# A change to a kernel

A Trainium2 kernel in raw Bass. Each change is traced through the code before it is run; then its result is given, and at the end why.

## The inputs

The reference program's inputs, by name, type and shape:

~~~text
x: float32 [64, 128, 128]
ctx_512: float32 [64, 77, 64]
L0_attn_W_in: float32 [512, 128]
L0_attn_b_in: float32 [512]
L0_attn_W_x: float32 [40, 256]
L0_attn_b_x: float32 [40]
L0_attn_W_dt: float32 [256, 8]
L0_attn_b_dt: float32 [256]
L0_attn_A_log: float32 [256, 16]
L0_attn_D: float32 [256]
L0_attn_W_out: float32 [128, 256]
L0_attn_b_out: float32 [128]
L0_xattn_ln1_g: float32 [128]
L0_xattn_ln1_b: float32 [128]
L0_xattn_ln2_g: float32 [128]
L0_xattn_ln2_b: float32 [128]
L0_xattn_a1_wq: float32 [16, 128, 32]
L0_xattn_a1_wk: float32 [16, 128, 32]
L0_xattn_a1_wv: float32 [16, 128, 32]
L0_xattn_a1_li1_w: float32 [512, 128]
L0_xattn_a1_li1_b: float32 [128]
L0_xattn_a1_lnx_g: float32 [128]
L0_xattn_a1_lnx_b: float32 [128]
L0_xattn_a1_lny_g: float32 [128]
L0_xattn_a1_lny_b: float32 [128]
L0_xattn_a1_ln3_g: float32 [128]
L0_xattn_a1_ln3_b: float32 [128]
L0_xattn_a1_li2_w: float32 [128, 512]
L0_xattn_a1_li2_b: float32 [512]
L0_xattn_a1_li3_w: float32 [512, 128]
L0_xattn_a1_li3_b: float32 [128]
L0_xattn_a2_wq: float32 [16, 128, 32]
L0_xattn_a2_wk: float32 [16, 64, 32]
L0_xattn_a2_wv: float32 [16, 64, 32]
L0_xattn_a2_li1_w: float32 [512, 128]
L0_xattn_a2_li1_b: float32 [128]
L0_xattn_a2_lnx_g: float32 [128]
L0_xattn_a2_lnx_b: float32 [128]
L0_xattn_a2_lny_g: float32 [64]
L0_xattn_a2_lny_b: float32 [64]
L0_xattn_a2_ln3_g: float32 [128]
L0_xattn_a2_ln3_b: float32 [128]
L0_xattn_a2_li2_w: float32 [128, 512]
L0_xattn_a2_li2_b: float32 [512]
L0_xattn_a2_li3_w: float32 [512, 128]
L0_xattn_a2_li3_b: float32 [128]
L0_ffn_W_r: float32 [128, 128]
L0_ffn_W_k: float32 [128, 128]
L0_ffn_W_v: float32 [128, 128]
L0_ffn_mu_r: float32 [128]
L0_ffn_mu_k: float32 [128]
L1_attn_q1_w: float32 [128, 128]
L1_attn_k1_w: float32 [128, 128]
L1_attn_k2_w: float32 [128, 128]
L1_attn_gw_w: float32 [1, 8]
L1_attn_sw_w: float32 [1, 8]
L1_attn_c_proj_w: float32 [128, 128]
L1_xattn_Wq: float32 [128, 128]
L1_xattn_bq: float32 [128]
L1_xattn_Wk: float32 [64, 128]
L1_xattn_bk: float32 [128]
L1_xattn_Wv: float32 [64, 128]
L1_xattn_bv: float32 [128]
L1_xattn_Wo: float32 [128, 128]
L1_xattn_bo: float32 [128]
L1_ffn_centroids: float32 [8, 128]
L1_ffn_gamma: float32 [8, 128]
L1_ffn_beta: float32 [8, 128]
L1_ffn_W1: float32 [8, 512, 128]
L1_ffn_b1: float32 [8, 512]
L1_ffn_W2: float32 [8, 128, 512]
L1_ffn_b2: float32 [8, 128]
~~~

## The kernel

This version passes the check below. Parts that the changes do not touch are left out, as marked.

~~~python
from contextlib import ExitStack
import numpy as np
import concourse.bass as bass
from concourse import mybir
F32 = mybir.dt.float32
BF16 = mybir.dt.bfloat16
I32 = mybir.dt.int32
U32 = mybir.dt.uint32
ALU = mybir.AluOpType
ACT = mybir.ActivationFunctionType
AX = mybir.AxisListType
T = 128
C = 128
P = 128
GROUP = 4
GT = GROUP * T
# ... lines 17 to 30 left out
    for _ in range(times):
        pe.matmul(bank[:, :].rearrange("p (a t) -> p a t", a=4), ident, bcast(ident, 1, 4))
class Phase:
# ... lines 34 to 38 left out
    def sb(self, name, shape, dt=F32):
        return self.stack.enter_context(self.nc.sbuf_tensor(f"{self.name}_{name}", shape, dt))
    def bank(self, name):
        return self.stack.enter_context(self.nc.psum_tensor(f"{self.name}_{name}", [P, 512], F32))
    def sem(self, name):
        s = self.nc.alloc_semaphore(name=f"{self.name}_{name}")
        self.sems.append(s)
        return s
# ... lines 47 to 51 left out
        self.nc.clear_and_free_semaphores(self.sems)
        self.nc.all_engine_barrier()
class Weights:
    def __init__(self):
        self.at, self.n, self.parts = {}, 0, []
    def add(self, name, a):
        a = np.asarray(a)
        assert a.ndim == 2 and a.shape[0] <= P
        self.at[name] = (self.n, a.shape)
        self.parts.append(a)
        self.n += a.shape[1]
    def packed(self):
        out = np.zeros((P, self.n), np.float32)
        for (at, shape), a in zip(self.at.values(), self.parts):
            out[: shape[0], at : at + shape[1]] = a
        return out
    def view(self, tile, name):
        at, (rows, cols) = self.at[name]
        return tile[0:rows, at : at + cols]
def row_stats(dve, src, stats, mv, done, base, mark):
    for b in range(GROUP):
        dve.bn_stats(stats[:, b, :], src(b)).then_inc(done, 1)
    dve.wait_ge(done, base + GROUP)
    dve.sem_inc(mark, 1)
    for b in range(GROUP):
        dve.bn_aggr(mv[:, b, :], stats[:, b, :]).then_inc(done, 1)
def inv_std(pool, power, mv, rstd, done, base):
    pool.tensor_scalar(rstd, mv[:, :, 1], EPS, None, ALU.add).then_inc(done, 1)
    pool.wait_ge(done, base + 1)
    pool.tensor_tensor(rstd, rstd, power, ALU.pow).then_inc(done, 1)
def normalise(dve, dst, src, mv, rstd):
    for b in range(GROUP):
        op = dve.tensor_scalar(dst(b), src(b), mv[:, b, 0:1], rstd[:, b:b + 1], ALU.subtract, ALU.mult)
    return op
def ssm_phase(nc, env, name, wd, w):
    X, XB, XC, NG = env["X"], env["XB"], env["XC"], env["NG"]
    N = 16
    U = 8
    UNIT = 4 * GT
    QUADS = 4 * NG
# ... lines 92 to 98 stand in the diff
        V = lambda k: w.view(wt, k)
        ident, w_in, b_in, w_x, b_x, w_dt, a_log, d_skip, w_out, bor, block32 = (V(k) for k in (
            "ident", "w_in", "b_in", "w_x", "b_x", "w_dt", "a_log", "d_skip", "w_out", "bor", "block32"))
        RX = w_x.shape[1] // 2
        STEP = slice(32, 41)
        INPUT = slice(64, 80)
        xT = ph.sb("xT", [P, 2, GT])
        xi = ph.sb("xi", [P, 2, 2, GT])
        zs = ph.sb("zs", [P, 2, 2, GT])
        dbc = ph.sb("dbc", [80, GT])
        Bt = ph.sb("Bt", [P, GROUP * N])
        spl = ph.sb("spl", [P, 2, GT])
        delta = ph.sb("delta", [P, 2, 2, GT])
        dx = ph.sb("dx", [P, 2, GT])
        dxT = ph.sb("dxT", [P, 2, 2, GROUP, P])
        nega = ph.sb("nega", [P, 2 * N])
        skip = ph.sb("skip", [P, 2, P])
        dA = ph.sb("dA", [P, 2, UNIT])
        yg = ph.sb("yg", [P, 2, GT])
        xr = ph.sb("xr", [P, GROUP, C])
        r = ph.sb("r", [P, GROUP, C])
        stats = ph.sb("stats", [P, GROUP, 6])
        mv = ph.sb("mv", [P, GROUP, 2])
        rstd = ph.sb("rstd", [P, GROUP])
        shift = ph.sb("shift", [P, GROUP])
        power = ph.sb("power", [P, GROUP])
        db = ph.stack.enter_context(nc.psum_tensor(f"{name}_db", [P, UNIT], F32))
        hC2 = ph.sb("hC2", [P, 32, T])
        y_pair = ph.stack.enter_context(nc.psum_tensor(f"{name}_y", [P, 2, GT], F32))
        yp = [y_pair[:, i, :] for i in range(2)]
        pair = ph.stack.enter_context(nc.psum_tensor(f"{name}_pj", [P, 2, GT], F32))
        pj = [pair[:, i, :] for i in range(2)]
        (x_in, setup, power_set, proj_mm, proj_read, c_out, dt_ready, dx_ready, diag_ready,
         dA_ready, dB_mm, h_ready, hC_dve, hC_pool, y_mm, y_step, out_mm, xr_ready, r_ready, vec, pool_step,
         x_out) = (ph.sem(k) for k in (
             "x_in", "setup", "power_set", "proj_mm", "proj_read", "c_out", "dt_ready", "dx_ready",
             "diag_ready", "dA_ready", "dB_mm", "h_ready", "hC_dve", "hC_pool", "y_mm", "y_step",
# ... lines 136 to 142 stand in the diff
        def chunked(ap):
            return ap.rearrange("p (b c t) -> p b c t", b=GROUP, c=4)
        def by_chunk(ap):
            return ap.rearrange("p (c b t) -> p b c t", c=4, b=GROUP)
        def diag(slot, c):
            return XB[:, 16 * slot + 4 * c:16 * slot + 4 * c + 4, :]
        def c_wide(q, k):
            return XB[:, 32 + 16 * (q % 2) + 4 * k:32 + 16 * (q % 2) + 4 * k + 4, :]
        def states(p):
            return XC[:, 16 * (p % 2):16 * (p % 2) + 16, :]
        def weighted(p):
            tile, at = (XC, 32 + 16 * (p % 2)) if p % 4 < 2 else (hC2, 16 * (p % 2))
            return tile[:, at:at + 16, :]
        def quarters():
            for r in range(2):
                for c in range(2):
                    yield r, c, slice(64 * r, 64 * r + 64), slice(64 * c, 64 * c + 64)
        def of_batch(tile, b):
            return tile[:, b * GT:(b + 1) * GT].rearrange("p (k t) -> p k t", k=4)
        def of_state(ap, k):
            return ap.rearrange("p (b k) t -> p b k t", k=4)[:, :, k, :]
        def lagged(g, p, lag):
            u = g * U + (p - lag)
            if isinstance(u, int) and not 0 <= u < NG * U:
                return None
            return u, (p - lag) % U, g if p >= lag else g - 1
        def there(g):
            return not (isinstance(g, int) and not 0 <= g < NG)
        def run(eng, head, step, ahead=None):
            for p in range(U):
                head(0, 0, p)
            if ahead:
                ahead()
            step(0, 0)
            with eng.Fori(1, NG - 2, 2) as g:
                step(g, 1)
                step(g + 1, 0)
            step(NG - 1, 1)
            step(NG, 0)
        def more(g):
            return not (isinstance(g, int) and g >= NG - 1)
# ... lines 184 to 194 stand in the diff
            def c_put(g, slot):
                sp.wait_ge(proj_read, g * N_ACT + 3)
                sp.dma_start(cdram[slot], dbc[0:N, :]).then_inc(c_out, 16)
                sp.wait_ge(c_out, g * 16 + 16)
            def c_get(g, slot, nq):
                if needed(2 * (4 * g + nq) - 2):
                    sp.wait_ge(hC_pool, 2 * (4 * g + nq) - 2)
                    sp.wait_ge(hC_dve, 2 * (4 * g + nq) - 2)
                sp.dma_start(XB[:, 32 + 16 * (nq % 2):48 + 16 * (nq % 2), :],
                             bcast(cdram[slot].rearrange("n (b t) -> (n b) t", b=GROUP)[16 * nq:16 * nq + 16, :], 0, P))\
                    .then_inc(c_in[nq % 2], 16)
            def step(g, slot):
                for nq in (1, 2, 3):
                    c_get(g, slot, nq)
                if more(g):
                    c_put(g + 1, 1 - slot)
                    c_get(g + 1, 1 - slot, 0)
            c_put(0, 0)
            c_get(0, 0, 0)
            step(0, 0)
            with sp.Fori(1, NG - 2, 2) as g:
                fetch(g + 1, 0)
                step(g, 1)
                fetch(g + 2, 1)
                step(g + 1, 0)
# ... lines 220 to 225 stand in the diff
                at = g * N_ACT
                if p == 0:
                    pe.wait_ge(xT_in[slot], 8 * (g - slot) + 16)
                    for j in range(2):
                        if needed(at - 1 + j):
                            pe.wait_ge(proj_read, at - 1 + j)
                        pe.matmul(pj[j][:, :], w_in[:, j * P:(j + 1) * P], xT[:, slot, :]).then_inc(proj_mm, 1)
                if p == 1:
                    pe.wait_ge(proj_read, at + 2)
                    pe.matmul(pj[0][0:RX, :], w_x[:, 0:RX], xi[:, slot, 0, :], start=True, stop=False)
                    pe.matmul(pj[0][0:RX, :], w_x[:, RX:2 * RX], xi[:, slot, 1, :], start=False, stop=True)\
                        .then_inc(proj_mm, 1)
                if p == 2:
                    pe.wait_ge(proj_read, at + 4)
                    pe.sem_inc(mark, 1)
                    for c in range(4):
                        mm = pe.transpose(pj[1][:, c * N:(c + 1) * N], dbc[INPUT, c * P:(c + 1) * P], ident[INPUT, INPUT])
                    mm.then_inc(proj_mm, 1)
                    for j in range(2):
                        if j == 1:
                            pe.wait_ge(proj_read, at + 5)
                        pe.matmul(pj[j][:, :], w_dt[STEP, j * P:(j + 1) * P], dbc[STEP, :]).then_inc(proj_mm, 1)
                if p == 5:
                    pe.wait_ge(dt_ready, (g + 1) * DT)
                    for j in range(2):
                        if j == 1 and needed(g - 1):
                            pe.wait_ge(r_ready, g - 1)
                        pe.matmul(pj[1 - j][:, :], w_in[:, (2 + j) * P:(3 + j) * P], xT[:, slot, :]).then_inc(proj_mm, 1)
                if p == 6:
                    pe.wait_ge(dx_ready, g + 1)
                    pe.wait_ge(proj_read, at + 7)
                    for j in range(2):
                        for c in range(4):
                            mm = pe.transpose(pj[j][:, c * P:(c + 1) * P], dx[:, j, c * P:(c + 1) * P], ident)
                        mm.then_inc(proj_mm, 1)
            def step(g, slot):
                for p in range(U):
                    if there(g):
                        u, nq, half = g * U + p, p // 2, p % 2
# ... lines 265 to 269 left out
                        for c in range(4):
                            for b in range(GROUP):
                                rows = slice(32 * b, 32 * b + 32)
# ... lines 273 to 276 left out
                        u, at, gy = now
                        nq = at // 2
                        if p % 2 == 1:
                            if nq == 0 and needed(gy * YS):
                                pe.wait_ge(y_step, gy * YS)
                            pe.wait_ge(hC_pool, u + 1)
                        else:
                            pe.wait_ge(hC_dve, u + 1)
                        pe.sem_inc(mark, 1)
                        for k in ((0, 1) if p % 2 == 1 else (2, 3)):
                            for r, c, rows, cols in quarters():
                                mm = pe.matmul(yp[r][cols, :].rearrange("p (b t) -> p b t", b=GROUP), ident[rows, rows],
                                               of_state(weighted(at - 1 + c)[rows], k), start=(nq == 0 and k == 0),
                                               stop=(nq == 3 and k == 3))
                        if p % 2 == 0:
                            mm.then_inc(y_mm, 1)
                    if p == 3 and there(g):
                        for r, c, rows, cols in quarters():
                            pe.matmul(chunked(yp[r][cols, :]), skip[rows, c, rows], by_chunk(xi[rows, slot, c, :]),
                                      start=False, stop=False)
                    if p == 4 and there(g - 1):
                        pe.wait_ge(y_step, g * YS)
                        if more(g) and there(g):
                            pe.wait_ge(dt_ready, (g + 2) * DT)
                        for b in range(GROUP):
                            for half in range(2):
                                mm = pe.matmul(pj[0][:, b * C:(b + 1) * C], yg[:, half, b * T:(b + 1) * T],
                                               w_out[:, half * C:(half + 1) * C], start=(half == 0), stop=(half == 1))
                        mm.then_inc(out_mm, 1)
                    if there(g) and more(g):
                        head(g + 1, 1 - slot, p)
                        if p >= 6:
                            if p == 6:
                                pe.wait_ge(proj_read, (g + 2) * N_ACT)
                            for j in range(2):
                                pe.matmul(pj[j][:, :], ident, dxT[:, 1 - slot, j, :, :].rearrange("p c d -> p (c d)"))
            run(pe, head, step)
            keep_warm(pe, pj[1], ident, 6)
        @block.scalar
        def _(act):
# ... lines 317 to 322 stand in the diff
                if p == 0:
                    for j in range(2):
                        act.wait_ge(proj_mm, at + j + 1)
                        if needed((g - 2) * PAIRS + 2):
                            act.wait_ge(y_mm, (g - 2) * PAIRS + 2)
                        act.activation(by_chunk(xi[:, slot, j, :]), chunked(pj[j][:, :]), ACT.Identity, bias=b_in[:, j:j + 1])\
                            .then_inc(proj_read, 1)
                if p == 1:
                    act.wait_ge(proj_mm, at + 3)
                    if needed(g):
                        act.wait_ge(c_out, g * 16)
                    act.activation(chunked(dbc[0:41, :]), by_chunk(pj[0][0:41, :]), ACT.Identity, bias=b_x[0:41, :])\
                        .then_inc(proj_read, 1)
                    act.activation(dbc[INPUT, :], pj[0][INPUT, :], ACT.Identity, bias=b_x[INPUT, :]).then_inc(proj_read, 1)
                if p == 2:
                    act.wait_ge(proj_mm, at + 4)
                    if needed(g * GROUP):
                        act.wait_ge(diag_ready, g * GROUP)
                    act.activation(Bt[:, :], pj[1][:, 0:GROUP * N], ACT.Identity).then_inc(proj_read, 1)
                    for j in range(2):
                        act.wait_ge(proj_mm, at + 5 + j)
                        if needed(g * DT):
                            act.wait_ge(dt_ready, g * DT)
                        act.activation(spl[:, j, :], pj[j][:, :], ACT.Abs).then_inc(dt_ready, 1)
                if p == 3:
                    act.wait_ge(dt_ready, g * DT + 2)
                    act.activation(spl[:, :, :], spl[:, :, :], ACT.Exp, scale=-1.0).then_inc(dt_ready, 1)
                    act.wait_ge(dt_ready, g * DT + 3)
                    act.activation(spl[:, :, :], spl[:, :, :], ACT.Ln, bias=1.0).then_inc(dt_ready, 1)
                if p == 5:
                    for j in range(2):
                        act.wait_ge(proj_mm, at + 7 + j)
                        if needed((g - 1) * YS):
                            act.wait_ge(y_step, (g - 1) * YS)
                        act.activation(zs[:, slot, j, :], pj[1 - j][:, :], ACT.Silu, bias=b_in[:, 2 + j:3 + j]).then_inc(proj_read, 1)
                    act.preload_act_table_set("natural_log_exp_and_others")
                if p == 6:
                    for j in range(2):
                        act.wait_ge(proj_mm, at + 9 + j)
                        if needed((g - 1) * U):
                            act.wait_ge(dB_mm, (g - 1) * U)
                        act.activation(dxT[:, slot, j, :, :].rearrange("p c d -> p (c d)"), pj[j][:, :], ACT.Identity)\
                            .then_inc(proj_read, 1)
            def decay(g, slot, p):
                u, nq, half = g * U + p, p // 2, p % 2
                if p == 0:
                    act.wait_ge(dt_ready, (g + 1) * DT)
                if needed(u - 1):
                    act.wait_ge(h_ready, u - 1)
                for k in range(4):
                    n = half * N + 4 * nq + k
                    o = act.activation(dA[:, p % 2, :].rearrange("p (b k t) -> p b k t", b=GROUP, k=4)[:, :, k, 1:T],
                                       by_batch(delta[:, slot, half, :])[:, :, 1:T], ACT.Exp, scale=nega[:, n:n + 1])
                o.then_inc(dA_ready, 1)
            def step(g, slot):
                for p in range(U):
                    if there(g):
                        if p < U - 1:
                            decay(g, slot, p + 1)
                        elif more(g):
                            decay(g + 1, 1 - slot, 0)
                    if p == 7 and there(g - 1):
                        act.wait_ge(pool_step, g * 4)
                        for b in range(GROUP):
                            o = act.activation(X[:, (g - 1) * GROUP + b, :], r[:, b, :], ACT.Identity, scale=rstd[:, b:b + 1],
                                               bias=shift[:, b:b + 1])
                        o.then_inc(x_out, 1)
                    if there(g) and more(g):
                        head(g + 1, 1 - slot, p)
# ... lines 392 to 403 stand in the diff
                if p == 3:
                    dve.wait_ge(dt_ready, g * DT + 4)
                    if needed((g - 1) * U - 1):
                        dve.wait_ge(dA_ready, (g - 1) * U)
                    dve.scalar_tensor_tensor(delta[:, slot].rearrange("p a t -> p (a t)"),
                                             pair[:, :, :].rearrange("p a t -> p (a t)"), 0.0,
                                             spl[:, :, :].rearrange("p a t -> p (a t)"), ALU.max, ALU.add)\
                        .then_inc(dt_ready, 1)
            def step(g, slot):
                for p in range(U):
                    if there(g):
                        u, nq, half = g * U + p, p // 2, p % 2
                        dve.wait_ge(dB_mm, u + 1)
                        dve.wait_ge(dA_ready, u + 1)
                        if needed(u - 1):
                            dve.wait_ge(hC_pool, u - 1)
                        dve.tensor_tensor_scan(states(p).rearrange("p m t -> p (m t)"), dA[:, p % 2, :], db[:, :], 0.0,
                                               ALU.mult, ALU.add).then_inc(h_ready, 1)
                        dve.wait_ge(h_ready, u + 1)
                        c_there(dve, g, nq)
                        if needed(g * PAIRS + nq - 1):
                            dve.wait_ge(y_mm, g * PAIRS + nq - 1)
                        dve.tensor_tensor(of_state(weighted(p), 3), of_state(states(p), 3), c_wide(nq, 3), ALU.mult)\
                            .then_inc(hC_dve, 1)
                    if p == 2 and there(g - 1):
                        dve.wait_ge(y_mm, g * PAIRS)
                        if needed(g - 1):
                            dve.wait_ge(out_mm, g - 1)
                        dve.tensor_tensor(yg[:, :, :].rearrange("p r t -> p (r t)"),
                                          y_pair[:, :, :].rearrange("p r t -> p (r t)"),
                                          zs[:, 1 - slot].rearrange("p r t -> p (r t)"), ALU.mult).then_inc(y_step, 1)
                    if p == 4 and there(g - 1):
                        dve.wait_ge(out_mm, g)
                        dve.wait_ge(xr_ready, g)
                        if needed(g - 1):
                            dve.wait_ge(x_out, g - 1)
                        dve.tensor_tensor(r[:, :, :], by_batch(pj[0][:, :]), xr[:, :, :], ALU.add).then_inc(r_ready, 1)
                    if p == 5 and there(g - 1):
                        dve.wait_ge(r_ready, g)
                        row_stats(dve, lambda b: r[:, b, :], stats[:, :, :], mv[:, :, :], vec, (g - 1) * VEC, mark)
                    if there(g) and more(g):
                        head(g + 1, 1 - slot, p)
            run(dve, head, step)
        @block.gpsimd
# ... lines 448 to 454 stand in the diff
                if p in (2, 3, 5, 6):
                    if p == 2:
                        pool.wait_ge(proj_read, g * N_ACT + 5)
                        if needed((g - 1) * U):
                            pool.wait_ge(dB_mm, (g - 1) * U)
                    for c in {2: (0,), 3: (1,), 5: (2,), 6: (3,)}[p]:
                        pool.tensor_tensor(diag(slot, c).rearrange("p q (k t) -> p (q k) t", k=4),
                                           bcast(Bt[:, c * N:(c + 1) * N], 2, 32), bcast(block32, 1, N), ALU.mult)\
                            .then_inc(diag_ready, 1)
                if p == 4:
                    pool.wait_ge(dt_ready, (g + 1) * DT)
                    if needed(g * PJ):
                        pool.wait_ge(proj_mm, g * PJ)
                    for j in range(2):
                        o = pool.tensor_tensor(by_chunk(dx[:, j, :]), chunked(delta[:, slot, j, :]),
                                               by_chunk(xi[:, slot, j, :]), ALU.mult)
                    o.then_inc(dx_ready, 1)
            def step(g, slot):
                for p in range(U):
                    if there(g):
                        u, nq = g * U + p, p // 2
                        pool.wait_ge(h_ready, u + 1)
                        c_there(pool, g, nq)
                        if needed(g * PAIRS + nq - 1):
                            pool.wait_ge(y_mm, g * PAIRS + nq - 1)
                        pool.tensor_tensor(
                            weighted(p).rearrange("p (b k) t -> p b k t", k=4)[:, :, 0:3, :],
                            states(p).rearrange("p (b k) t -> p b k t", k=4)[:, :, 0:3, :],
# ... lines 483 to 488 stand in the diff
                        head(g + 1, 1 - slot, p)
                    if p == 5 and there(g - 1):
                        pool.wait_ge(vec, g * VEC)
                        if needed(g - 1):
                            pool.wait_ge(x_out, g - 1)
                        pool.sem_inc(mark, 1)
                        inv_std(pool, power[:, :], mv[:, :, :], rstd[:, :], pool_step, (g - 1) * 4)
                        pool.wait_ge(pool_step, (g - 1) * 4 + 2)
                        pool.tensor_tensor(shift[:, :], mv[:, :, 0], rstd[:, :], ALU.mult).then_inc(pool_step, 1)
                        pool.wait_ge(pool_step, (g - 1) * 4 + 3)
                        pool.sem_inc(mark, 1)
                        pool.tensor_scalar(shift[:, :], shift[:, :], -1.0, None, ALU.mult).then_inc(pool_step, 1)
            run(pool, head, step)
def wide_attention_phase(nc, env, name, wd, w, kind):
    X, XB, XC, NG = env["X"], env["XB"], env["XC"], env["NG"]
    own = kind == "self"
    D = 32
    HD = 16 * D
    TK = T if own else env["S"]
    CK = C if own else env["CTX"]
    NT = HD // P
    N = NG * GROUP
    SCALE = float(D) ** -0.5
    with Phase(nc, name) as ph:
        wt, loaded = env["weights"][name]
        V = lambda k: w.view(wt, k)
        ident, wq, wk, wv, wo, bor, gx, bx, gy, by, sel = (V(k) for k in (
            "ident", "wq", "wk", "wv", "wo", "bor", "gx", "bx", "gy", "by", "sel"))
        bias_q, bias_k, bias_v = ph.sb("bias_q", [P, NT]), ph.sb("bias_k", [P, NT]), ph.sb("bias_v", [P, HD])
        pick = ph.sb("pick", [P, 4, P], BF16)
        ident16 = ph.sb("ident16", [P, P], BF16)
        ones = ph.sb("ones", [P, 32])
        xin = ph.sb("xin", [P, GROUP, C])
        xT = ph.sb("xT", [P, GT])
        qT = ph.sb("qT", [P, 2, NT, GT])
        kT = ph.sb("kT", [P, 2, NT, GROUP * TK])
        v = ph.sb("v", [P, 2, GROUP, HD])
        stats = ph.sb("stats", [P, 2, GROUP, 6])
        mv = ph.sb("mv", [P, 2, GROUP, 2])
# ... lines 528 to 546 left out
        pj = [pair[:, i, :] for i in range(2)]
        (bias_mm, folded, power_set, s1_mm, max_ready, split_ready, turn_mm, nmT_ready, s2_mm, exp_ready,
         mask_ready, sum_mm, ln_ready, rinv_ready, pv_mm, oT_ready, out_mm, out_read, vec, pool_step, x1_normed,
         x1_ready, xin_ready, x1b_ready, proj_mm, by_act, by_dve, xc_ready) = (ph.sem(k) for k in (
# ... lines 551 to 554 left out
        ctx_in = [ph.sem(f"ctx_in{i}") for i in range(2)]
        mark = ph.sem("mark")
        padded = ph.sem("padded")
# ... lines 558 to 598 left out
        def half(h):
            return slice(CK * h, CK * h + CK)
        def k_cols(j):
            return slice(2 * TK * (j % 3), 2 * TK * (j % 3) + 2 * TK)
# ... lines 603 to 619 left out
        def _(pe):
# ... lines 621 to 626 left out
            def job_own(g, n):
# ... lines 628 to 635 left out
                elif what == "q":
                    if i == 0:
                        pe.wait_ge(*emptied(0, g))
                    mm = pe.matmul(bank[:, :], wq[:, i * P:(i + 1) * P], xT[:, :])
                elif what == "k":
                    mm = pe.matmul(bank[:, :], wk[:, i * P:(i + 1) * P], xT[:, :])
                else:
                    mm = pe.matmul(bank[:, 0:HD], xT[:, i * T:(i + 1) * T], wv)
                mm.then_inc(proj_mm, 1)
            def job_context(g, n):
# ... lines 646 to 659 left out
                elif what == "q":
                    pe.wait_ge(*emptied(n - 2, g))
                    mm = pe.matmul(pj[i % 2][:, :], wq[:, i * P:(i + 1) * P], xT[:, :])
# ... lines 663 to 673 left out
            def first_scores(n):
# ... lines 675 to 683 left out
                for j in range(NT):
                    for r in range(4):
                        rows = slice(32 * r, 32 * r + 32)
# ... lines 687 to 696 left out
            def second_scores(n):
                s, b = n // GROUP % 2, n % GROUP
                pe.wait_ge(nmT_ready, n + 1)
                for j in range(NT):
                    for r in range(4):
# ... lines 702 to 705 left out
                        rows = slice(32 * r, 32 * r + 32)
                        pe.matmul(sc[r][0:TK, j * T:(j + 1) * T], pick[rows, j, 0:TK], nmT[rows, n % 2, :],
                                  start=True, stop=False)
                    for r in range(4):
                        rows = slice(32 * r, 32 * r + 32)
# ... lines 711 to 769 left out
        def _(act):
            act.preload_act_table_set("natural_log_exp_and_others")
            act.wait_ge(loaded, 16)
            def empty(g, n):
# ... lines 774 to 777 left out
                if what == "x":
                    op = act.activation(xT[:, :], pj[g * NJ % 2 if own else 0][:, :], ACT.Identity)
# ... lines 780 to 817 left out
            def x1_norm(g):
                act.wait_ge(pool_step, g * POOL + 4)
                moved(lambda b: XC[:, g * GROUP + b, :], lambda b: X[:, g * GROUP + b, :], 0).then_inc(x1_normed, 1)
# ... lines 821 to 851 left out
        def _(dve):
# ... lines 853 to 873 left out
            def x1_stats(g):
# ... lines 875 to 877 left out
                row_stats(dve, lambda b: X[:, g * GROUP + b, :], stats[:, 0], mv[:, 0], vec, g * VEC, mark)
# ... lines 879 to 922 left out
            def maxima(n):
# ... lines 924 to 926 left out
                for r in range(4):
                    dve.tensor_reduce(nmax[:, r, :], sc[r][:, 0:4 * TK].rearrange("p (h t) -> p h t", h=4),
                                      AX.X, ALU.max, negate=True).then_inc(max_ready, 1)
# ... lines 930 to 984 left out
        def _(pool):
# ... lines 986 to 1001 left out
            def x1_spread(g):
                gb = slice(g * GROUP, (g + 1) * GROUP)
# ... lines 1004 to 1026 left out
            def residual(g):
                gb = slice(g * GROUP, (g + 1) * GROUP)
# ... lines 1029 to 1068 left out
def narrow_attention_phase(nc, env, name, wd, w):
    X, NG = env["X"], env["NG"]
# ... lines 1071 to 1077 left out
    with Phase(nc, name) as ph:
# ... lines 1079 to 1087 left out
        xT = ph.sb("xT", [P, GT])
# ... lines 1089 to 1111 left out
        pj = [pair[:, i, :] for i in range(2)]
        (bias_mm, setup, power_set, s1_mm, max_ready, split_ready, turn_mm, nmT_ready, s2_mm, exp_ready,
         sum_mm, ln_ready, rinv_ready, pv_mm, oT_ready, out_mm, out_read, vec, pool_step, x1b_ready,
         proj_mm, by_act, v_ready, x_out) = (ph.sem(k) for k in (
             "bias_mm", "setup", "power_set", "s1_mm", "max_ready", "split_ready", "turn_mm",
             "nmT_ready", "s2_mm", "exp_ready", "sum_mm", "ln_ready", "rinv_ready", "pv_mm", "oT_ready", "out_mm",
             "out_read", "vec", "pool_step", "x1b_ready", "proj_mm", "by_act", "v_ready", "x_out"))
        ctx_in = [ph.sem(f"ctx_in{i}") for i in range(2)]
        w2_in = ph.sem("w2_in")
        v_zeroed = ph.sem("v_zeroed")
# ... lines 1122 to 1148 left out
        (numbered, row_mm, xe_ready, score_mm, pick_step, count_mm, place, listed, sorting) = (ph.sem(k) for k in (
            "numbered", "row_mm", "xe_ready", "score_mm", "pick_step", "count_mm", "place", "listed", "sorting"))
        own_keys = ph.sem("own_keys")
        scattered = [ph.sem(f"scattered{i}") for i in range(RING)]
        PICK, PLACE, SORT = 7, 4, 4
        mark = ph.sem("mark")
# ... lines 1155 to 1160 left out
        def half(h):
            return slice(CK * h, CK * h + CK)
# ... lines 1163 to 1167 left out
        def ring(g):
            return slice(g % RING * GROUP, (g % RING + 1) * GROUP)
# ... lines 1170 to 1173 left out
        def _(sp):
            ahead, ahead_loaded, ahead_in_dram = env["next"][name]
            sp.dma_start(ahead[:, :], ahead_in_dram).then_inc(ahead_loaded, 16)
            for g in range(NG):
# ... lines 1178 to 1180 left out
                if 1 <= g <= E + 1:
                    at = slice((g - 1) * FE, g * FE)
# ... lines 1183 to 1187 left out
        def _(pe):
            pe.wait_ge(loaded, 16)
            pe.wait_ge(setup, 1)
            pe.matmul(pj[1][:, 0:C], bv128[:, :], wo).then_inc(bias_mm, 1)
            keep_warm(pe, ob, ident, 1)
            pe.wait_ge(setup, SET)
            def turn_x(g):
                if g:
                    pe.wait_ge(v_ready, 2 * g)
                for b in range(GROUP):
                    mm = pe.transpose(pj[0][:, b * T:(b + 1) * T], X[:, g * GROUP + b, :], ident)
                mm.then_inc(proj_mm, 1)
            def queries(g):
# ... lines 1201 to 1203 left out
                pe.matmul(pj[1][:, :], wq, xT[:, :]).then_inc(proj_mm, 1)
# ... lines 1205 to 1216 left out
            def first_scores(n):
# ... lines 1218 to 1221 left out
                for two in range(2):
# ... lines 1223 to 1226 left out
                    for r in (2 * two, 2 * two + 1):
                        rows = slice(32 * r, 32 * r + 32)
# ... lines 1229 to 1238 left out
            def second_scores(n):
                s, b = n // GROUP % 2, n % GROUP
                pe.wait_ge(nmT_ready, n + 1)
                for j in range(4):
                    for r in range(4):
# ... lines 1244 to 1247 left out
                        rows = slice(32 * r, 32 * r + 32)
                        pe.matmul(sc[r][0:TK, j * T:(j + 1) * T], pick[rows, j, 0:TK], nmT[rows, b % 2, :],
                                  start=(j == 0), stop=False)
                for r in range(4):
                    rows = slice(32 * r, 32 * r + 32)
# ... lines 1253 to 1337 left out
        def _(act):
            act.preload_act_table_set("natural_log_exp_and_others")
            act.wait_ge(loaded, 16)
            act.wait_ge(setup, SET)
            def turned_x(g):
                act.wait_ge(proj_mm, g * NJ + 1)
                act.activation(xT[:, :], pj[0][:, :], ACT.Identity).then_inc(by_act, 1)
# ... lines 1345 to 1398 left out
        def _(dve):
            dve.wait_ge(loaded, 16)
            dve.tensor_copy(bv128[:, :], V("bv").broadcast_to([P, P])).then_inc(setup, 1)
            dve.tensor_copy(pick[:, :, :], bcast(sel, 2, P)).then_inc(setup, 1)
            dve.tensor_copy(ident16[:, :], ident).then_inc(setup, 1)
            dve.memset(nsplit[:, :, :], 0.0).then_inc(setup, 1)
            dve.memset(ones[:, :, :], 0.0).then_inc(setup, 1)
            dve.tensor_scalar(scale_q[:, :], own_head, SCALE, None, ALU.mult).then_inc(setup, 1)
            dve.wait_ge(setup, 6)
            for j in range(4):
                last = dve.memset(ones[:, j, D * j:D * j + D], 1.0)
            last.then_inc(setup, 1)
            dve.tensor_scalar(bias_q[:, :], scale_q[:, :], V("bq"), None, ALU.mult).then_inc(setup, 1)
            dve.tensor_scalar(bias_all[:, :], V("bq"), SCALE, None, ALU.mult).then_inc(setup, 1)
            dve.wait_ge(bias_mm, 1)
            dve.tensor_tensor(bias_o[:, :], pj[1][:, 0:C], V("bor")[:, 0:C], ALU.add).then_inc(setup, 1)
            dve.wait_ge(setup, SET)
# ... lines 1416 to 1433 left out
            def maxima(n):
                if n:
                    dve.wait_ge(split_ready, 2 * n)
                for r in range(4):
                    dve.wait_ge(s1_mm, 2 * n + r // 2 + 1)
                    dve.tensor_reduce(nmax[:, r, :], sc[r][:, 0:4 * TK].rearrange("p (h t) -> p h t", h=4),
                                      AX.X, ALU.max, negate=True).then_inc(max_ready, 1)
# ... lines 1441 to 1473 left out
            def choose(g):
# ... lines 1475 to 1481 left out
                dve.tensor_reduce(best, found, AX.X, ALU.max).then_inc(pick_step, 1)
# ... lines 1483 to 1487 left out
                dve.tensor_reduce(kbest[:, s, :], key[:, s], AX.X, ALU.max).then_inc(pick_step, 1)
# ... lines 1489 to 1491 left out
                dve.tensor_reduce(here[:, s, :], mine[:, s].rearrange("p b e -> p e b"), AX.X, ALU.add).then_inc(pick_step, 1)
                dve.wait_ge(pick_step, at + 6)
                dve.tensor_tensor(so_far[:, (g + 1) % 3, :], so_far[:, g % 3, :], here[:, s, :], ALU.add).then_inc(pick_step, 1)
            def locate(g):
# ... lines 1496 to 1500 left out
                dve.tensor_reduce(posf[:, s, :], key[:, s], AX.X, ALU.add).then_inc(place, 1)
# ... lines 1502 to 1507 left out
            def make_table():
# ... lines 1509 to 1511 left out
                dve.tensor_reduce(ntile[:, :], filled[:, :, :], AX.X, ALU.add).then_inc(listed, 1)
# ... lines 1513 to 1517 left out
                dve.tensor_reduce(owner[:, :], past[:, :, :], AX.X, ALU.add).then_inc(listed, 1)
# ... lines 1519 to 1521 left out
                dve.tensor_reduce(begin[:, :], past[:, :, :], AX.X, ALU.max).then_inc(listed, 1)
# ... lines 1523 to 1552 left out
        def _(pool):
# ... lines 1554 to 1557 left out
            pool.wait_ge(setup, SET)
            def residual(g):
# ... lines 1560 to 1562 left out
                pool.tensor_tensor(x1b[:, g % 2], X[:, g * GROUP:(g + 1) * GROUP, :], bcast(bias_o[:, :], 1, GROUP), ALU.add)\
# ... lines 1564 to 1599 left out
def mlp_phase(nc, env, name, wd, w, last):
    X, XB, XC, NG = env["X"], env["XB"], env["XC"], env["NG"]
    YS = 3
    with Phase(nc, name) as ph:
# ... lines 1604 to 1622 left out
        (bias_mm, folded, power_set, vec_x, vec_y, pool_x, pool_y, z_ready, z_turned, zT_ready, h_mm, h_ready,
         y_mm, resid_ready, y_ready, y_normed, y_scaled, out_ready) = (ph.sem(k) for k in (
# ... lines 1625 to 1629 left out
        mark = ph.sem("mark")
# ... lines 1631 to 1633 left out
        def rows_of(g):
            return slice(g * GROUP, (g + 1) * GROUP)
# ... lines 1636 to 1697 left out
        def _(dve):
# ... lines 1699 to 1716 left out
            def norm_y(g):
                dve.wait_ge(pool_y, 2 * (g + 1))
                normalise(dve, lambda b: X[:, g * GROUP + b, :] if last else y[:, g % YS, b, :],
# ... lines 1720 to 1734 left out
        def _(pool):
# ... lines 1736 to 1738 left out
            def residual(g):
# ... lines 1740 to 1743 left out
                if last:
                    pool.wait_ge(resid_ready, RES * g + 1)
                    pool.sem_inc(mark, 1)
                    pool.tensor_tensor(resid[:, g % 2], resid[:, g % 2], X[:, rows_of(g), :], ALU.add)\
# ... lines 1748 to 1777 left out
def channel_mix_phase(nc, env, name, wd, w):
    X, NG = env["X"], env["NG"]
    YS = 3
    with Phase(nc, name) as ph:
# ... lines 1782 to 1785 left out
        xT = ph.sb("xT", [P, 2, GROUP, T + 1])
# ... lines 1787 to 1796 left out
        (power_set, folded, zeroed, x_turned, xT_ready, r_mm, k_mm, r_ready, k_ready, k2_ready, out_mm,
         out_read, y_ready, vec, pool_step, x_out) = (ph.sem(n) for n in (
# ... lines 1799 to 1802 left out
        mark = ph.sem("mark")
# ... lines 1804 to 1811 left out
        def _(pe):
            pe.wait_ge(folded, 6)
            pe.wait_ge(zeroed, 1)
            def turn(g):
                if g >= 2:
                    pe.wait_ge(xT_ready, g - 1)
                for b in range(GROUP):
                    mm = pe.transpose(tp[g % 2][:, b * T:(b + 1) * T], X[:, g * GROUP + b, :], ident)
                mm.then_inc(x_turned, 1)
            def keys(g):
# ... lines 1822 to 1824 left out
                pe.matmul(kp[g % 2][:, :], wk, xT[:, g % 2, :, 1:T + 1], start=True, stop=False)
                pe.matmul(kp[g % 2][:, :], wk_prev, xT[:, g % 2, :, 0:T], start=False, stop=True).then_inc(k_mm, 1)
            def receptances(g):
                if g >= 2:
                    pe.wait_ge(r_ready, g - 1)
                for b in range(GROUP):
                    pe.matmul(rp[g % 2][:, b * C:(b + 1) * C], xT[:, g % 2, b, 1:T + 1], wr, start=True, stop=False)
                    mm = pe.matmul(rp[g % 2][:, b * C:(b + 1) * C], xT[:, g % 2, b, 0:T], wr_prev, start=False, stop=True)
# ... lines 1833 to 1851 left out
        def _(act):
            act.wait_ge(zeroed, 1)
            def turned(g):
# ... lines 1855 to 1857 left out
                act.activation(xT[:, g % 2, :, 1:T + 1], by_batch(tp[g % 2][:, :]), ACT.Identity).then_inc(xT_ready, 1)
# ... lines 1859 to 1876 left out
        def _(dve):
# ... lines 1878 to 1883 left out
            def gated(g):
# ... lines 1885 to 1891 left out
                dve.tensor_tensor(y[:, g % YS], y[:, g % YS], X[:, g * GROUP:(g + 1) * GROUP, :], ALU.add).then_inc(y_ready, 1)
# ... lines 1893 to 1896 left out
            def norm(g):
                dve.wait_ge(pool_step, 2 * (g + 1))
                normalise(dve, lambda b: X[:, g * GROUP + b, :], lambda b: y[:, g % YS, b, :], mv[:, g % 2], rstd[:, g % 2])\
# ... lines 1900 to 1906 left out
        def _(pool):
            pool.memset(power[:, :], -0.5).then_inc(power_set, 1)
            pool.memset(xT[:, :, :, 0:1], 0.0).then_inc(zeroed, 1)
# ... lines 1910 to 1927 left out
def linear_attention_phase(nc, env, name, wd, w):
    X, XC, NG = env["X"], env["XC"], env["NG"]
# ... lines 1930 to 1936 left out
    with Phase(nc, name) as ph:
# ... lines 1938 to 1943 left out
        xT = ph.sb("xT", [P, GT])
# ... lines 1945 to 1970 left out
        pj = [ph.bank(f"proj{i}") for i in range(2)]
        (power_set, setup, zeroed, fold_mm, folded, qn_ready, vp_ready, proj_mm, by_act, by_dve, s1_mm, s2_mm, m1_dve, m1_act,
         m1_pool, m2_dve, m2_act, m2_pool, av1_mm, o1_ready, e_mm, e_ready, av2_mm, o12_ready, out_mm, out_read, vec,
         pool_step, x_out) = (ph.sem(n) for n in (
             "power_set", "setup", "zeroed", "fold_mm", "folded", "qn_ready", "vp_ready", "proj_mm", "by_act", "by_dve", "s1_mm",
             "s2_mm", "m1_dve", "m1_act", "m1_pool", "m2_dve", "m2_act", "m2_pool", "av1_mm", "o1_ready", "e_mm",
             "e_ready", "av2_mm", "o12_ready", "out_mm", "out_read", "vec", "pool_step", "x_out"))
        mark = ph.sem("mark")
# ... lines 1979 to 2003 left out
        def _(pe):
            pe.wait_ge(loaded, 16)
            pe.matmul(pj[1][:, 0:H], wkT, sw).then_inc(fold_mm, 1)
            def head(g, slot, half):
                if half == (0, 0):
                    if g:
                        pe.wait_ge(by_dve, (g - 1) * N_DVE + 14)
                    for b in range(GROUP):
                        mm = pe.transpose(pj[0][:, b * T:(b + 1) * T], X[:, g * GROUP + b, :], ident)
                    mm.then_inc(proj_mm, 1)
                if half == (0, 1):
# ... lines 2015 to 2018 left out
                    pe.matmul(pj[1][:, :], wk, xT[:, :]).then_inc(proj_mm, 1)
                if half == (1, 0):
                    pe.wait_ge(by_act, g * N_ACT + 2)
                    for b in range(GROUP):
                        mm = pe.matmul(pj[1][:, b * 2 * H:(b + 1) * 2 * H], xT[:, b * T:(b + 1) * T], gs[:, :])
                    mm.then_inc(proj_mm, 1)
                if half == (1, 1):
                    pe.matmul(pj[0][:, :], wk2, xT[:, :]).then_inc(proj_mm, 1)
                if half == (2, 0):
                    pe.wait_ge(by_dve, g * N_DVE + 5)
                    pe.matmul(pj[1][:, 2 * BH:3 * BH], tri, ga[:, 0, :]).then_inc(proj_mm, 1)
                    pe.matmul(pj[0][:, :], wq, xT[:, :]).then_inc(proj_mm, 1)
# ... lines 2031 to 2044 left out
            def scores(keys, queries, b, done):
                for r in range(4):
                    rows = slice(32 * r, 32 * r + 32)
# ... lines 2048 to 2055 left out
            def step(g, slot, more):
                for p in range(GROUP):
# ... lines 2058 to 2068 left out
                    if now := lagged(g, p, 2, slot):
                        n, gv, b, s = now
                        pe.wait_ge(o1_ready, n + 1)
                        if n == 0:
                            pe.wait_ge(setup, 1)
# ... lines 2074 to 2116 left out
        def _(act):
            act.preload_act_table_set("natural_log_exp_and_others")
            act.wait_ge(loaded, 16)
            def head(g, slot, half):
                N = g * N_ACT
                if half == (0, 0):
                    act.wait_ge(proj_mm, g * PJ + 1)
                    act.activation(xT[:, :], pj[0][:, :], ACT.Identity).then_inc(by_act, 1)
# ... lines 2125 to 2195 left out
        def _(dve):
            dve.wait_ge(loaded, 16)
            dve.tensor_copy(gs[:, 0:H], gw).then_inc(folded, 1)
            dve.tensor_scalar(neg[:, :], ident, -1.0, None, ALU.mult).then_inc(setup, 1)
# ... lines 2200 to 2240 left out
            def normed(g):
                dve.wait_ge(pool_step, (g + 1) * 2)
                normalise(dve, lambda b: X[:, g * GROUP + b, :], lambda b: y[:, g % 2, b, :], mv[:, :, :], rstd[:, :])\
                    .then_inc(x_out, 1)
            def step(g, slot, more):
                for p in range(GROUP):
# ... lines 2247 to 2270 left out
                    if now := lagged(g, p, 3, slot):
                        n, _, b, s = now
                        dve.wait_ge(out_mm, n + 1)
                        dve.tensor_tensor(y[:, s, b, :], acc[b % 2][:, 2 * T:2 * T + C], X[:, n, :], ALU.add).then_inc(out_read, 1)
# ... lines 2275 to 2293 left out
        def _(pool):
# ... lines 2295 to 2300 left out
            def head(g, slot, half):
                if half == (2, 0):
# ... lines 2303 to 2307 left out
                    pool.tensor_copy(vp[:, slot].rearrange("p b r (j c) -> p (b r) j c", j=4)[:, :, :, 0:D],
                                     X[:, g * GROUP:(g + 1) * GROUP, :].rearrange("p b (r j d) -> p (b r) j d", r=4, j=4))\
# ... lines 2310 to 2334 left out
def experts_phase(nc, env, name, wd, w, out):
    X, XB, XC, NG, E = env["X"], env["XB"], env["XC"], env["NG"], env["E"]
    table = env["sorted"]
    NB = NG * GROUP
# ... lines 2339 to 2353 left out
    with Phase(nc, name) as ph:
# ... lines 2355 to 2373 left out
        (powered, gate_step, vec_z, pool_z, z_ready, zturned, zT_ready, hid_mm, hid_ready, y_mm, r_ready, x_ready, vec_r,
         pool_r, res_ready, idx_ready) = (ph.sem(k) for k in (
             "powered", "gate_step", "vec_z", "pool_z", "z_ready", "zturned", "zT_ready", "hid_mm", "hid_ready", "y_mm",
             "r_ready", "x_ready", "vec_r", "pool_r", "res_ready", "idx_ready"))
        we_in = [ph.sem(f"we_in{i}") for i in range(WS)]
        rt_in = [ph.sem(f"rt_in{i}") for i in range(RT)]
        stored = [ph.sem(f"stored{i}") for i in range(2)]
        mark = ph.sem("mark")
# ... lines 2382 to 2576 left out
def decoder_kernel(nc, dram, weights, NB, S, CTX, E, out, phases=PHASES):
    ctx = ExitStack()
    with ctx:
        X, XB, XC = (ctx.enter_context(nc.sbuf_tensor(n, [P, NB, C], F32)) for n in ("X", "XB", "XC"))
        env = {"X": X, "XB": XB, "XC": XC, "NG": NB // GROUP, "S": S, "CTX": CTX, "E": E}
        env["x"] = dram["x"].rearrange("b t c -> t b c")
        env["xT"] = dram["xT"]
# ... lines 2584 to 2592 left out
        at, (_, n) = weights["experts"].at["w2"]
# ... lines 2594 to 2622 left out
def lay_out_weights(i):
# ... lines 2624 to 2724 left out
    E, F, _ = a("W1").shape
    NB = f["x"].shape[0]
# ... lines 2727 to 2740 left out
def prepare(nc, i, phases=PHASES):
    x, c, E = np.asarray(i["x"]), np.asarray(i["ctx_512"]), np.asarray(i["L1_ffn_gamma"]).shape[0]
    arrays = {
        "x": x,
        "xT": np.ascontiguousarray(x.transpose(2, 0, 1)).reshape(C, -1),
# ... lines 2746 to 2769 left out
~~~

## The check

Each version is built for the chip and then run in the instruction-level simulator with its race detector on. The run must end, and the outputs must be finite and agree with the reference within bounds. A version can fail by a data race, a semaphore race, a deadlock, NaN or inf, wrong values, a read of memory that it has not written, or a refusal by the build. The simulator fills memory that was never written with NaN and refuses most reads of bytes that still belong to an earlier tile.

## Change 1, to the kernel above

~~~diff
--- before.py
+++ after.py
@@ -92,7 +92,7 @@
     PJ, N_ACT, DT, YS = 10, 9, 5, 1
     PAIRS = U // 2
     VEC = 2 * GROUP
-    SETUP = 6
+    SETUP = 5
     cdram = env["c_rows"]
     with Phase(nc, name) as ph:
         wt, loaded = env["weights"][name]
@@ -136,7 +136,7 @@
              "out_mm", "xr_ready", "r_ready", "vec", "pool_step", "x_out"))
         xT_in = [ph.sem(f"xT_in{i}") for i in range(2)]
         c_in = [ph.sem(f"c_in{i}") for i in range(2)]
-        mark = ph.sem("mark")
+        mark, cleared = ph.sem("mark"), ph.sem("cleared")
         block = ph.block()
         def c_there(eng, g, nq):
             eng.wait_ge(c_in[nq % 2], g * 32 + 16 * (nq // 2) + 16)
@@ -184,11 +184,13 @@
         @block.sync
         def _(sp):
             sp.dma_start(wt[:, :], wd).then_inc(loaded, 16)
+            sp.dma_start(xT[:, 0, :], env["xT"][:, 0:GT]).then_inc(xT_in[0], 16)
+            sp.dma_start(xT[:, 1, :], env["xT"][:, GT:2 * GT]).then_inc(xT_in[1], 16)
+            for g in range(4):
+                quarter = slice(g * NG, (g + 1) * NG)
+                sp.dma_start(X[:, quarter, :], env["x"][:, quarter, :]).then_inc(x_in, 16)
             ahead, ahead_loaded, ahead_in_dram = env["next"][name]
             sp.dma_start(ahead[:, :], ahead_in_dram).then_inc(ahead_loaded, 16)
-            sp.dma_start(xT[:, 0, :], env["xT"][:, 0:GT]).then_inc(xT_in[0], 16)
-            sp.dma_start(xT[:, 1, :], env["xT"][:, GT:2 * GT]).then_inc(xT_in[1], 16)
-            sp.dma_start(X[:, :, :], env["x"]).then_inc(x_in, 16)
             def fetch(g, slot):
                 sp.wait_ge(proj_mm, (g - 2) * PJ + 8)
                 sp.dma_start(xT[:, slot, :], env["xT"][:, bass.ds(g * GT, GT)]).then_inc(xT_in[slot], 16)
@@ -220,6 +222,9 @@
             step(NG - 1, 1)
         @block.tensor
         def _(pe):
+            pe.wait_ge(cleared, 1)
+            for _ in range(5):
+                pe.matmul(pj[1][:, :], dA[:, 0, 0:P], dA[:, 0, 0:GT])
             pe.wait_ge(loaded, 16)
             pe.wait_ge(setup, SETUP)
             def head(g, slot, p):
@@ -317,6 +322,7 @@
             act.preload_act_table_set("natural_log_exp_and_others")
             act.wait_ge(loaded, 16)
             act.activation(nega[:, :], a_log, ACT.Exp).then_inc(setup, 1)
+            act.wait_ge(cleared, 1)
             act.wait_ge(setup, SETUP)
             def head(g, slot, p):
                 at = g * PJ
@@ -392,12 +398,13 @@
             run(act, head, step, lambda: decay(0, 0, 0))
         @block.vector
         def _(dve):
-            dve.memset(dA[:, :, :], 0.0).then_inc(setup, 1)
+            dve.memset(dA[:, :, :], 0.0).then_inc(cleared, 1)
             dve.wait_ge(loaded, 16)
             for j in range(2):
                 dve.tensor_scalar(skip[:, j, :], ident, d_skip[:, j:j + 1], None, ALU.mult).then_inc(setup, 1)
             dve.memset(Bt[:, :], 0.0).then_inc(setup, 1)
-            dve.wait_ge(setup, 5)
+            dve.wait_ge(cleared, 1)
+            dve.wait_ge(setup, 4)
             dve.tensor_scalar(nega[:, :], nega[:, :], -1.0, None, ALU.mult).then_inc(setup, 1)
             dve.wait_ge(setup, SETUP)
             def head(g, slot, p):
@@ -448,7 +455,6 @@
         def _(pool):
             pool.memset(power[:, :], -0.5).then_inc(power_set, 1)
             pool.wait_ge(power_set, 1)
-            pool.wait_ge(x_in, 16)
             pool.wait_ge(loaded, 16)
             pool.wait_ge(setup, SETUP)
             def head(g, slot, p):
@@ -483,6 +489,7 @@
                             XB[:, 32 + 16 * (nq % 2):48 + 16 * (nq % 2), :].rearrange("p (k b) t -> p b k t", k=4)[:, :, 0:3, :],
                             ALU.mult).then_inc(hC_pool, 1)
                     if p == 1 and there(g - 1):
+                        pool.wait_ge(x_in, 64)
                         pool.tensor_tensor(xr[:, :, :], X[:, bass.ds((g - 1) * GROUP, GROUP), :], bcast(bor, 1, GROUP),
                                            ALU.add).then_inc(xr_ready, 1)
                     if there(g) and more(g):
~~~

### Trace

1. The hunks in order.
- `SETUP` goes from 6 to 5.
- A semaphore `cleared` is allocated beside `mark`.
- In the sync block, both `xT` loads move ahead of the `ahead` load. The single load of `X` becomes four, each of `NG` entries and each adding 16 to `x_in`.
- The tensor block gains a wait on `cleared` and five matmuls reading `dA[:, 0, ...]` into `pj[1]`.
- The scalar block gains `act.wait_ge(cleared, 1)`.
- In the vector block, the memset of `dA` increments `cleared`, and the wait before the negation becomes `cleared` 1 and `setup` 4.
- The pool block loses `pool.wait_ge(x_in, 16)` from its prologue and gains `pool.wait_ge(x_in, 64)` before the `xr` addition.

2. Count of `setup`. The increments left are the scalar `Exp` (1), two `skip` operations (2), the memset of `Bt` (1) and the negation of `nega` (1), so 5 in all. `SETUP = 5` needs all of them. Before the negation only four increments exist, and `dve.wait_ge(setup, 4)` needs every one, so no other mix can meet it. The `Exp` that writes `nega` is among the four, and the negation therefore reads finished bytes. The scalar engine's later reads of `nega` in `decay` stand behind `act.wait_ge(setup, SETUP)`.

3. Does the negation or the scalar engine form a cycle? The `Exp` needs only `loaded`. `cleared` comes from the first vector instruction, which has no wait. The tensor engine waits on `cleared`, `loaded` and then `setup` 5, and no setup increment comes from the tensor engine. The three prologues all finish.

4. Coverage of the four `X` loads. `X` has shape `[P, NB, C]` and `NG` is `NB // GROUP` with `GROUP = 4`. The slices are `0:NG`, `NG:2NG`, `2NG:3NG` and `3NG:4NG`. Together they cover all of `NB` once, with no overlap. `env["x"]` is arranged as `t b c`, so the same middle slice on the DRAM side names the same entries. With 128 partitions on both sides the shapes are `[128, NG, 128]` each. The Python variable `g` of this loop is a plain local, and `fetch(g, slot)` has its own parameter.

5. Can `x_in` be met early or mixed? Four loads share the semaphore, and the Trainium skill's page on DMA warns that an intermediate value of a shared semaphore does not tell which bytes have landed. The only printed wait is for 64, which is 4 × 16, the full sum. It can pass only when all four are complete. No later load adds to it. In the loop the wait repeats with the same value and is met at once.

6. Who relied on the removed pool wait? The pool's prologue then goes to `head`, which reads `Bt`, `block32`, `delta` and `xi` and writes `XB` and `dx`; none of these is `X`. The products in `step` read `XC` and `XB` and write `XC` or `hC2`. The first read of `X` is at `p == 1 and there(g - 1)`. For the static call `step(0, 0)`, `there(-1)` is false. The first trip of the loop has g = 1, reads entries 0:4, and now has the wait directly before it. The last call, `step(NG, 0)`, reads group `NG - 1`, behind the same wait.

7. Is the scalar engine's write of `X` ordered behind the loads? At `p == 7` it waits `act.wait_ge(pool_step, g * 4)`. For g = 1 that is 4, reached by the pool's fourth operation at `p == 5`. Those operations come after the pool passed `x_in` 64 at `p == 1` of the same step. Each write also needs `rstd` and `r`, where `r` needs `xr_ready`. So a quarter load can never land over a result, even for g = 1 against the fourth quarter.

8. The new matmuls: operands. `dA` is `[P, 2, UNIT]` with `UNIT = 2048`. The stationary slice `dA[:, 0, 0:128]` is 128 by 128 and the moving slice `dA[:, 0, 0:512]` is 128 by 512. The output `pj[1]` is 512 fp32 columns, 2048 bytes, which is one bank: `pair` is `[P, 2, GT]`, and its second half is the second bank. Both inputs are SBUF fp32, as in the other matmuls. The memset covers all of `dA`, and `pe.wait_ge(cleared, 1)` comes before the first read, so the values are zero rather than unwritten.

9. Could the leftover in `pj[1]` spoil a result? The first real use is `pe.matmul(pj[j][:, :], w_in..., xT[:, slot, :])` with j = 1, a single matmul with no flags. The same plain form is what overwrites `pj[1]` on every group. The warm matmuls carry the same form, and would leave zeros, which add nothing even under accumulation. The first readers of the bank, on the scalar engine, wait for `proj_mm` 2. The vector engine's first read is behind `dt_ready` 4.

10. Does a write to `dA` overtake the matmuls that read it? The first writer is `decay(0, 0, 0)`, which waits `dt_ready` 5. That count rests on the scalar `Abs` operations behind `proj_mm` 5 and 6, raised by matmuls issued after the five. The Trainium skill's page on TensorE states that matmuls start and complete in program order, so `proj_mm` reaching 1 already means the five are done. The fourth and later writes are further still.

11. Does the scalar engine still see the zeroed column of `dA`? It writes only `1:T`, and column 0 rests on the memset. `act.wait_ge(cleared, 1)` replaces the share that `SETUP` had carried. The vector engine waits on `cleared` itself, before its scan reads `dA`. The pool does not touch `dA`, so losing that share costs it nothing.

12. Moved `ahead` load. It writes the next phase's weight tile, and its semaphore `ahead_loaded` still gets 16. Nothing printed in this phase reads that tile. The `xT` loads keep one semaphore per slot; the tensor engine waits 16 for slot 0 at g = 0 and 8·0 + 16 = 16 for slot 1 at g = 1, as before.

13. Resources. One semaphore more joins about 28 in this phase and is listed for clearing through `ph.sem`. The lines of `Phase` that build the closing barrier are partly left out. No SBUF or PSUM is added.

14. Weighing. No fault was found. The riskiest new access is the tensor engine's read of `dA` before the weights arrive; `pe.wait_ge(cleared, 1)` closes its start, and the `proj_mm` and `dt_ready` chain closes its end. The later read of `X` is closed by `pool.wait_ge(x_in, 64)`. The forecast is that the version passes.

Verdict before the run: it passes the check (chance of passing: 92 in 100).

### Result

The version passed the check.

## Why change 1 passed

A near version failed with a semaphore race:

~~~text
SemaphoreRace: PE (I-218) waits for semaphore $110 ssm_setup >= 1, which can be met by DVE (I-1876) (incremented it to 1) and also by Activation (I-1383) (incremented it to 5): on hardware the wait may pass after either.
~~~

From that version to this one:

~~~diff
--- before.py
+++ after.py
@@ -93,5 +93,5 @@
     PAIRS = U // 2
     VEC = 2 * GROUP
-    SETUP = 6
+    SETUP = 5
     cdram = env["c_rows"]
     with Phase(nc, name) as ph:
@@ -137,5 +137,5 @@
         xT_in = [ph.sem(f"xT_in{i}") for i in range(2)]
         c_in = [ph.sem(f"c_in{i}") for i in range(2)]
-        mark = ph.sem("mark")
+        mark, cleared = ph.sem("mark"), ph.sem("cleared")
         block = ph.block()
         def c_there(eng, g, nq):
@@ -223,5 +223,5 @@
         @block.tensor
         def _(pe):
-            pe.wait_ge(setup, 1)
+            pe.wait_ge(cleared, 1)
             for _ in range(5):
                 pe.matmul(pj[1][:, :], dA[:, 0, 0:P], dA[:, 0, 0:GT])
@@ -323,4 +323,5 @@
             act.wait_ge(loaded, 16)
             act.activation(nega[:, :], a_log, ACT.Exp).then_inc(setup, 1)
+            act.wait_ge(cleared, 1)
             act.wait_ge(setup, SETUP)
             def head(g, slot, p):
@@ -398,10 +399,11 @@
         @block.vector
         def _(dve):
-            dve.memset(dA[:, :, :], 0.0).then_inc(setup, 1)
+            dve.memset(dA[:, :, :], 0.0).then_inc(cleared, 1)
             dve.wait_ge(loaded, 16)
             for j in range(2):
                 dve.tensor_scalar(skip[:, j, :], ident, d_skip[:, j:j + 1], None, ALU.mult).then_inc(setup, 1)
             dve.memset(Bt[:, :], 0.0).then_inc(setup, 1)
-            dve.wait_ge(setup, 5)
+            dve.wait_ge(cleared, 1)
+            dve.wait_ge(setup, 4)
             dve.tensor_scalar(nega[:, :], nega[:, :], -1.0, None, ALU.mult).then_inc(setup, 1)
             dve.wait_ge(setup, SETUP)
~~~

The place most likely to break is the tensor engine's new early read of `dA[:, 0, ...]`, which starts before the weights have landed. It needs proof that the memset of `dA` has finished. `pe.wait_ge(cleared, 1)` gives that proof, because the only increment of `cleared` is on `dve.memset(dA[:, :, :], 0.0)`.

The near version waited on `setup` 1 instead. There the memset and the scalar `Exp` of `nega` both incremented `setup`, and nothing ordered one after the other. The message names that pair: DVE incremented it to 1, Activation to 5, and the wait "may pass after either". An `Exp` that came first would have released the matmuls before the zeros were written. The rule comes from the message: a wait must not be satisfiable by different unordered increments.

Moving the memset off `setup` leaves five increments: one `Exp`, two `skip` operations, the memset of `Bt` and the negation. `SETUP = 5` needs all five, and `dve.wait_ge(setup, 4)` needs all four that precede the negation. `dve.wait_ge(cleared, 1)` stands before the negation, so even `setup` 5 still implies that `dA` is clear.

The four loads on `x_in` are safe by the same rule. The only printed wait asks for 64, their full sum. Behaviour on a chip is not run.

The trace in hindsight. The forecast was right. Steps 2 and 8 decided it: every `setup` wait needs the full set of increments issued by then, and `cleared` has a single source ahead of the first read of `dA`. Step 5 closed the other shared semaphore with 4 × 16 = 64.

Step 13 is false in its count: "joins about 28". The printed names give 22 in the tuple, two `xT_in`, two `c_in` and `mark`, so 27 stood before and 28 stand after. Nothing rests on it.

Step 13 also touches left-out lines of `Phase`; the pass settles, for this build and simulation, that the extra semaphore fits and is cleared cleanly. The pass also settles there the matmuls' operands and the later `x_in` wait.

To carry over. When an early instruction is added that needs only one of several setup steps, check that its wait is on a semaphore which only that step increments, or that every increment the wait does not count is ordered after the wait or after the increments it counts; then recount the totals of the semaphore that lost an increment.
